# A change to a kernel

A Trainium2 kernel in raw Bass. Each change is traced through the code before it is run; then its result is given, and at the end why.

## The inputs

The reference program's inputs, by name, type and shape:

~~~text
L0_attn_x: float32 [32, 256, 128]
L0_attn_w_qkv: float32 [384, 128]
L0_attn_w_out: float32 [128, 128]
L0_attn_b_out: float32 [128]
L0_attn_random_features: float32 [64, 8]
L0_ffn_wqkv: float32 [2, 128, 1536]
L0_ffn_q_scale: float32 [2, 64]
L0_ffn_k_scale: float32 [2, 64]
L0_ffn_wo: float32 [2, 512, 128]
L0_ffn_ln_g: float32 [2, 128]
L0_ffn_ln_b: float32 [2, 128]
L0_ffn_w1: float32 [2, 128, 682]
L0_ffn_b1: float32 [2, 682]
L0_ffn_w2: float32 [2, 341, 128]
L0_ffn_b2: float32 [2, 128]
~~~

## The kernel

This version passes the check below. Parts that the changes do not touch are left out, as marked.

~~~python
from contextlib import ExitStack
import numpy as np
import concourse.bass as bass
from concourse import mybir
F32 = mybir.dt.float32
BF16 = mybir.dt.bfloat16
ALU = mybir.AluOpType
ACT = mybir.ActivationFunctionType
AX = mybir.AxisListType
P = 128
TPB = 2
ROWS = 257
HEADS_A, DIM_A, FEAT = 16, 8, 64
GH = 8
HEADS, DH, WIN = 8, 64, 64
# ... lines 16 to 36 left out
    before = np.where(i > j, MASKED, 0.0)
    odd = np.concatenate([before, own], 1)
    even = np.concatenate([own, before], 1)
    first = np.concatenate([own, np.full((WIN, WIN), MASKED)], 1)
    both = [np.concatenate([first, odd], 0), np.concatenate([even, odd], 0)]
# ... lines 42 to 55 left out
def build(nc, x, w_qkv, w_out, b_out, rf, wqkv, q_scale, k_scale, wo, ln_g, ln_b, w1, b1, w2, b2, out,
          upto=5):
    B, N, D = x.shape
    assert N == TPB * P and D == P
    L, _, QKV = wqkv.shape
    INNER = QKV // 3
    HID = w2.shape[1]
    HC = (HID + P - 1) // P
# ... lines 64 to 71 left out
    with ExitStack() as ctx:
# ... lines 73 to 78 left out
        ident = sb("ident", [P, P])
# ... lines 80 to 93 left out
        bout = sb("bout", [P, D])
# ... lines 95 to 105 left out
        bank = [pairs[n // 2][:, 512 * (n % 2):512 * (n % 2) + 512] for n in range(8)]
# ... lines 107 to 110 left out
        zero_out = sem("zero_out")
# ... lines 112 to 117 left out
        def load(eng, dst, src):
            eng.dma_start(dst, src).then_inc(w_in, 16)
            n_w[0] += 16
        def load_late(eng, dst, src):
            eng.dma_start(dst, src).then_inc(late_in, 16)
            n_late[0] += 16
        block = ctx.enter_context(nc.Block())
        def setup_sync(sp):
            for b in range(2):
                sp.dma_start(xa[:, b], x[b:b + 1].rearrange("b (t p) d -> p (b t) d", p=P)).then_inc(A[f"x_in{b}"], 16)
# ... lines 128 to 134 left out
        def late_loads(sp, part):
            if not 0 <= part <= 2 * L:
                return
            if part == 0:
                for n in range(2 * L):
                    sp.dma_start(y_d[n][:, 0, :], zrow[:, :]).then_inc(zero_out, 16)
                load_late(sp, tabs[:].rearrange("p a t d -> p (a t d)"), tabs_c.ap() if hasattr(tabs_c, "ap") else tabs_c)
                load_late(sp, masks_f[:].rearrange("p t d -> p (t d)"), mask_c.ap() if hasattr(mask_c, "ap") else mask_c)
                load_late(sp, wqkv_s[:], wqkv.rearrange("l p n -> p l n"))
                load_late(sp, w1_s[:], w1.rearrange("l p n -> p l n"))
                return
            l = (part - 1) // 2
            if part % 2 == 1:
                load_late(sp, wo_s[:, l], wo[l].rearrange("(c p) d -> p c d", p=P))
                for c in range(HC):
                    load_late(sp, w2_s[0:HW[c], l, c, :], w2[l, c * P:c * P + HW[c], :])
                    for g in range(2):
                        with nc.allow_non_contiguous_dma(reason="a bias, once"):
                            load_late(sp, b1_s[0:HW[c], l, g, c:c + 1],
                                      b1[l, g * HID + c * P:g * HID + c * P + HW[c]].rearrange("(p a) -> p a", a=1))
            else:
                with nc.allow_non_contiguous_dma(reason="a gain and a bias, once"):
                    load_late(sp, lngb[:, l, 0:1], ln_g[l].rearrange("(p a) -> p a", a=1))
                    load_late(sp, lngb[:, l, 1:2], ln_b[l].rearrange("(p a) -> p a", a=1))
                load_late(sp, b2_s[:, l, :], b2[l:l + 1, :].broadcast_to([P, D]))
                for s, src in enumerate((q_scale, k_scale)):
                    load_late(sp, scales[:, 2 * l + s, 0, :], src[l:l + 1, :].broadcast_to([P, DH]))
                    load_late(sp, scales[:, 2 * l + s, 1, 0:DH // 2],
                              src[l:l + 1, DH // 2:DH].broadcast_to([P, DH // 2]))
                    load_late(sp, scales[:, 2 * l + s, 1, DH // 2:DH],
                              src[l:l + 1, 0:DH // 2].broadcast_to([P, DH // 2]))
        def setup_gpsimd(pool):
            nc.gpsimd.memset(ident[:], 0.0).then_inc(set_c, 1)
            pool.wait_ge(set_c, 1)
            nc.gpsimd.affine_select(out=ident[:], in_=ident[:], compare_op=ALU.not_equal, fill=1.0, base=0,
                                    pattern=[[-1, P]], channel_multiplier=1).then_inc(set_c, 1)
            nc.gpsimd.memset(half_neg[:], -0.5).then_inc(set_c, 1)
        def setup_vector(dve):
# ... lines 173 to 176 left out
            nc.vector.tensor_copy(ident_b[:], ident[:]).then_inc(set_done, 1)
            dve.wait_ge(w_in, n_w[0])
            nc.vector.tensor_copy(rf_rep[:], rf_raw[:].unsqueeze(1).broadcast_to([FEAT, P // DIM_A, DIM_A])
# ... lines 180 to 184 left out
            nc.vector.tensor_tensor(rfa[:].rearrange("p (h f) -> p h f", f=FEAT),
                                    bank[4][:, 0:FEAT].unsqueeze(1).broadcast_to([P, 4, FEAT]),
                                    hones[:, P:P + 4].unsqueeze(2).broadcast_to([P, 4, FEAT]), ALU.mult
                                    ).then_inc(set_done, 1)
            dve.wait_ge(set_done, 2 + 1 + 5)
            nc.vector.tensor_tensor(rfx[:], rfa[:], rfn[:], ALU.add).then_inc(set_done, 1)
        N_SET = 2 + 1 + 6
        N_LATE = N_SET + 1 + 4 * L
        def setup_late(dve, part):
            if part == 0:
                dve.wait_ge(late_in, n_late[0])
                nc.vector.tensor_copy(masks[:], masks_f[:]).then_inc(set_done, 1)
            elif part in range(1, L + 1):
                l = part - 1
                for a in range(4):
                    s = scales[:, 2 * l + a // 2, a % 2, :].unsqueeze(1).broadcast_to([P, TPB, DH])
                    nc.vector.tensor_tensor(ltab[:, l, a], tabs[:, a], s, ALU.mult).then_inc(set_done, 1)
        def late_done(eng):
            eng.wait_ge(set_done, N_LATE)
            eng.wait_ge(late_in, n_late[0])
        def setup_tensor(pe):
            pe.wait_ge(set_c, 2)
            pe.wait_ge(w_in, n_w[0])
            for c in range(4):
                nc.tensor.transpose(bank[c][:, 0:P], wq_raw[:, c, :], ident[:]).then_inc(set_ps, 1)
            pe.wait_ge(set_rf, 1)
            nc.tensor.transpose(bank[4][:, 0:FEAT], rf_rep[:].rearrange("f r d -> f (r d)"), ident[0:FEAT, 0:FEAT]
                                ).then_inc(set_ps, 1)
        def setup_done(eng):
            eng.wait_ge(set_done, N_SET)
            eng.wait_ge(set_c, 3)
            eng.wait_ge(w_in, n_w[0])
        kvb = sb("kvb", [P, 2, 4, 2, 32])
        vaug = sb("vaug", [P, 2, TPB, GH, 2, 16])
        nrm = sb("nrm", [P, 2 * N])
        a_yo = sb("a_yo", [P, 2, TPB, D])
# ... lines 221 to 223 left out
        xa = sa("xa", [P, 2, TPB, D])
        a_st = sa("a_st", [P, TPB, 6])
        a_mv = sa("a_mv", [P, TPB, 2])
        a_ve = sa("a_ve", [P, TPB])
        a_rs = sa("a_rs", [P, TPB])
        a_xn = sa("a_xn", [P, TPB, D])
        a_xT = sa("a_xT", [P, 2, N])
        qkT = sa("qkT", [P, 2 * N])
        qkm = sa("qkm", [P, 2, 2 * N])
        xn2 = sa("xn2", [P, 2, 2, 2, N])
        a_sq = sa("a_sq", [P, 2 * N])
        kf = sa("kf", [P, TPB, 2 * GH * FEAT])
        qf = sa("qf", [P, GH, N])
        a_rd = sa("a_rd", [P, N])
        a_oT = sa("a_oT", [P, N])
        a_exp = sa("a_exp", [P, 1])
        a_y = sa("a_y", [P, 2, TPB, D])
        xr = sa("xr", [P, 2, TPB, D])
        a_y2 = sa("a_y2", [P, TPB, D])
        a_rr = sa("a_rr", [P, N])
        a_kvT = sa("a_kvT", [P, N])
        a_st2, a_st3 = (sa(f"a_st{k}", [P, TPB, 6]) for k in (2, 3))
        a_mv2, a_mv3 = (sa(f"a_mv{k}", [P, TPB, 2]) for k in (2, 3))
# ... lines 247 to 253 stand in the diff
        FT = 2 * TPB
        f_h = sb("f_h", [P, 2, FT, D])
        f_y = sb("f_y", [P, 2, FT, D])
        f_x1 = sb("f_x1", [P, 2, FT, D])
        f_st = sb("f_st", [P, FT, 6])
        f_mv = sb("f_mv", [P, FT, 2])
        f_ve = sb("f_ve", [P, FT])
        f_rs = sb("f_rs", [P, FT])
        f_xn = sb("f_xn", [P, FT, D])
        f_hT = sb("f_hT", [P, 2, FT * P])
        f_g = sb("f_g", [P, HC, FT * P])
        f_u = sb("f_u", [P, 2, HC, FT * P])
        f_yb = sb("f_yb", [P, 2, FT, D])
        f_yn = sb("f_yn", [P, 2, FT, D])
# ... lines 268 to 271 left out
        f_ln = sb("f_ln", [P, FT, D])
        f_o = sb("f_o", [P, 2, FT, D])
        hs = sb("hs", [P, 2, TPB, D])
        yt = sb("yt", [P, 2, TPB, D])
        hT = sb("hT", [P, TPB, P])
        sq = sb("sq", [P, 2 * INNER])
# ... lines 278 to 289 left out
        ve = sb("ve", [P, 2, HEADS, DH])
# ... lines 291 to 297 left out
        yn = sb("yn", [P, 2, TPB, D])
        T = {k: sem("T_" + k) for k in (
            "h_in0", "h_in1", "y_in0", "y_in1", "ve0", "ve1", "hT_ps", "hT", "q_ps", "k_ps", "v_ps", "qs", "ks", "v",
            "ss", "ssm", "rr", "qm", "qrot", "km", "ka", "krot", "qT_ps", "qT", "kT_ps", "kT", "s_ps", "mx", "nb",
            "pe", "po", "le", "lo", "ne", "no", "pe_ps", "po_ps", "pTe", "pTo", "o_ps", "oT", "w_ps", "yn",
            "out0", "out1")}
        G = {k: sem("F_" + k) for k in (
            "in0", "in1", "y_in0", "y_in1", "x1_in0", "x1_in1", "st", "mv", "ve", "rs", "xn", "hT_ps", "hT", "g_ps", "a_ps", "g", "u", "yb", "w_ps", "yn",
            "st2", "mv2", "ve2", "rs2", "ln", "o", "out0", "out1")}
        def until(eng, s, v):
            if isinstance(v, int) and v <= 0:
                return
            eng.wait_ge(s, v)
        def apart(eng):
            eng.sem_inc(passed, 1)
        def inv_std(pool, ve, rs, mv, stats_ready, v, ve_sem, rs_sem):
            until(pool, stats_ready, v)
            apart(pool)
            nc.gpsimd.tensor_scalar(ve, mv, EPS_LN, None, ALU.add).then_inc(ve_sem, 1)
            pool.wait_ge(ve_sem, v)
            nc.gpsimd.tensor_tensor(rs, ve, half_neg[:, 0:ve.shape[-1]], ALU.pow).then_inc(rs_sem, 1)
        def stats(dve, src, st, mv, tiles, st_sem, v, mv_sem):
            for t in range(tiles):
                nc.vector.bn_stats(st[:, t, :], src[:, t, :]).then_inc(st_sem, 1)
            dve.wait_ge(st_sem, v)
            apart(dve)
# ... lines 324 to 329 stand in the diff
        class Stages:
            def __init__(self, i):
                def held(d):
                    return not isinstance(i, int) or 0 <= i - d < B
                self.load, self.pre, self.next, self.ahead = held(-4), held(-3), held(-2), held(-1)
                self.now, self.behind, self.tail, self.last = held(0), held(1), held(2), held(3)
        def steps(eng, step, between=None):
            def one(i, odd=True):
                step(i, Stages(i), odd=odd)
                if between and isinstance(i, int):
                    between(i)
            for i in range(-4, 6):
                one(i)
            with eng.Fori(6, B - 5, 2) as i:
                one(i, odd=False)
                one(i + 1, odd=True)
            for i in range(B - 4, B + 1):
                one(i)
        def par_of(i, odd):
            return i % 2 if isinstance(i, int) else int(odd)
# ... lines 350 to 356 stand in the diff
                n = i - 1
                until(sp, A["x1"], n - 1)
                sp.dma_start(xr[:, 1 - p], x[bass.ds(n, 1)].rearrange("b (t p) d -> p (b t) d", p=P)
                             ).then_inc(A[f"xr_in{1 - p}"], 16)
            if on.last and part in (None, 1):
                n = i - 3
                sp.wait_ge(A["x1"], n + 1)
                sp.dma_start(x1_d[bass.ds(n, 1)].rearrange("b (t p) d -> p (b t) d", p=P), a_x1[:, 1 - p]
                             ).then_inc(A[f"out{1 - p}"], 16)
                sp.wait_ge(A["yo"], n + 1)
                sp.dma_start(y_d[0][bass.ds(n, 1), 1:ROWS, :].rearrange("b (t p) d -> p (b t) d", p=P),
                             a_yo[:, 1 - p]).then_inc(A[f"out{1 - p}"], 16)
        def a_pool(pool, i, on, odd=True, part=None):
# ... lines 370 to 372 left out
            if on.last and part in (None, 1):
                pool.wait_ge(A["yn"], n + 1)
                pool.wait_ge(A[f"xr_in{1 - p}"], 16 * half_count(n))
                until(pool, A[f"out{1 - p}"], 32 * (half_count(n) - 1))
                nc.gpsimd.tensor_tensor(a_x1[:, 1 - p], a_y2[:], xr[:, 1 - p], ALU.add).then_inc(A["x1"], 1)
            if on.tail and part in (None, 1):
                inv_std(pool, a_ve2[:], a_rs2[:], a_mv2[:, :, 1], A["mv2"], k + 1, A["ve2"], A["rs2"])
            if on.last and part in (None, 2):
                inv_std(pool, a_ve3[:], a_rs3[:], a_mv3[:, :, 1], A["mv3"], n + 1, A["ve3"], A["rs3"])
            if on.pre:
                inv_std(pool, a_ve[:], a_rs[:], a_mv[:, :, 1], A["mv"], i + 4, A["ve"], A["rs"])
            if on.ahead:
                pool.wait_ge(A["sq"], i + 2)
                until(pool, A["xn2"], 2 * i + 2)
                for a in range(2):
                    j = nc.gpsimd.tensor_tensor(qkm[:, a], qkT[:],
                                                hones[:, P + 4 + a:P + 5 + a].broadcast_to([P, 2 * N]), ALU.mult)
                j.then_inc(A["qkm"], 1)
            if on.last and part in (None, 3):
                pool.wait_ge(A["rs3"], n + 1)
                apart(pool)
                for t in range(TPB):
                    j = nc.gpsimd.tensor_scalar(a_yo[:, 1 - p, t, :], a_x1[:, 1 - p, t, :], a_mv3[:, t, 0:1],
                                                a_rs3[:, t:t + 1], ALU.subtract, ALU.mult)
                j.then_inc(A["yo"], 1)
        def a_act(act, i, on, odd=True):
            p = par_of(i, odd)
            n = i - 1
            if on.behind:
# ... lines 402 to 406 left out
            if on.now:
                act.wait_ge(A["ss_ps"], i + 1)
                until(act, A["xn2"], 2 * i)
                nc.scalar.activation(nrm[:], bank[4][:], ACT.Sqrt).then_inc(A["nrm"], 1)
                act.wait_ge(A["v_ps"], i + 1)
                until(act, A["kvT_ps"], i - 1)
                for t in range(TPB):
                    e = nc.scalar.copy(vaug[:, p, t, :, 0, :],
                                       bank[6][:, N + t * P:N + (t + 1) * P].rearrange("p (j e) -> p j e", e=16))
# ... lines 416 to 424 left out
            if on.ahead:
                act.wait_ge(A["qk_ps"], i + 2)
                nc.scalar.activation(a_sq[:], bank[4][:], ACT.Square)
                until(act, A["qkm"], i + 1)
                nc.scalar.copy(qkT[:], bank[4][:]).then_inc(A["sq"], 1)
            if on.next:
                act.wait_ge(A["xT_ps"], i + 3)
                until(act, A["v_ps"], i + 1)
                nc.scalar.copy(a_xT[:, p], bank[6][:, 0:N]).then_inc(A["xT"], 1)
        def a_pe(pe, i, on, odd=True):
# ... lines 435 to 437 left out
            if on.behind:
                pe.wait_ge(A["kf"], 2 * n + 2)
                for a in range(2):
                    for c in range(4):
                        r = slice(32 * c, 32 * c + 32)
                        m = nc.tensor.matmul(bank[c][:, a * N:(a + 1) * N], rfx[r, a * P:(a + 1) * P],
                                             xn2[r, 1 - p, a, 0, :], start=True, stop=True)
                m.then_inc(A["qf_ps"], 1)
            if on.behind:
# ... lines 447 to 451 left out
                            j = 2 * c + r
                            m = nc.tensor.matmul(bank[5][32 * c:32 * c + 32, r * P:(r + 1) * P],
                                                 vaug[:, 1 - p, t, j].rearrange("p a e -> p (a e)"),
                                                 kf[:, t, j * P:(j + 1) * P],
                                                 start=(t == 0), stop=(t == TPB - 1))
                m.then_inc(A["kvT_ps"], 1)
# ... lines 458 to 475 stand in the diff
                until(pe, A["v"], i)
                for t in range(TPB):
                    m = nc.tensor.matmul(bank[6][:, N + t * P:N + (t + 1) * P], a_xT[:, p, t * P:(t + 1) * P],
                                         wT[:, 2, :], start=True, stop=True)
                m.then_inc(A["v_ps"], 1)
            if on.ahead:
                pe.wait_ge(A["xT"], i + 2)
                until(pe, A["nrm"], i + 1)
                for c in range(2):
                    m = nc.tensor.matmul(bank[4][:, c * N:(c + 1) * N], wT[:, c, :], a_xT[:, 1 - p], start=True, stop=True)
                m.then_inc(A["qk_ps"], 1)
            if on.now:
                until(pe, A["qf"], 2 * i)
                for a in range(2):
                    pe.wait_ge(A["xn2"], 2 * i + a + 1)
                    for t in range(TPB):
                        for c in range(4):
                            r = slice(32 * c, 32 * c + 32)
                            m = nc.tensor.matmul(bank[c][:, t * N + a * P:t * N + (a + 1) * P],
# ... lines 495 to 497 left out
            if on.behind:
                pe.wait_ge(A["kv"], n + 1)
                pe.wait_ge(A["qf"], 2 * n + 2)
                if on.tail:
                    pe.wait_ge(A["y"], k + 1)
                for a in range(2):
                    for r in range(2):
                        for c in range(4):
                            m = nc.tensor.matmul(bank[7][32 * c:32 * c + 32, a * N:(a + 1) * N], kvb[:, a, c, r, :],
                                                 qf[:, 2 * c + r, :], start=(r == 0), stop=(r == 1))
                m.then_inc(A["o_ps"], 1)
            if on.next:
                pe.wait_ge(A["rs_xn"], i + 3)
                until(pe, A["xT"], i + 2)
                until(pe, A["v"], i + 1)
                for t in range(TPB):
                    m = nc.tensor.transpose(bank[6][:, t * P:(t + 1) * P], a_xn[:, t, :], ident[:])
                m.then_inc(A["xT_ps"], 1)
        def a_dve(dve, i, on, odd=True, part=None):
            p = par_of(i, odd)
            n = i - 1
            k = i - 2
            l = i - 3
            if on.tail and part in (None, 0):
                dve.wait_ge(A["o_ps"], k + 1)
# ... lines 523 to 541 stand in the diff
                kv = bank[5][:, N:N + 32 * GH].rearrange("p (r c a h e) -> p c r a h e", c=4, r=2, a=2, h=2)
                for h in range(2):
                    for r in range(2):
                        j = nc.vector.tensor_copy(
                            kvb[64 * h:64 * h + 64, :, :, r, 16 * r + 8 * h:16 * r + 8 * h + 8],
                            kv[64 * h:64 * h + 64, :, r, :, h, :].rearrange("p c a e -> p a c e"))
                j.then_inc(A["kv"], 1)
            if on.now:
                dve.wait_ge(A["nrm"], i + 1)
                dve.wait_ge(A["qkm"], i + 1)
                until(dve, A["qf_ps"], i - 1)
                for a in range(2):
# ... lines 554 to 559 stand in the diff
                for t in range(TPB):
                    j = normal(a_y2, a_y[:, 1 - p], a_mv2, a_rs2, t)
                j.then_inc(A["yn"], 1)
            if on.next:
                dve.wait_ge(A["rs"], i + 3)
                until(dve, A["xT_ps"], i + 2)
                for t in range(TPB):
# ... lines 567 to 586 stand in the diff
            def __init__(self, l, i, p, s, lag):
                back, self.t = divmod(s - lag, 2)
                self.end = 2 * B * (l + 1)
                self.b = i + back
                self.live = not isinstance(i, int) or 0 <= self.b < B
                self.p = (p + back) % 2
                self.n = l * B + self.b
                self.x = 2 * self.n + self.t
                self.l = l
        def swapped(on, src, dst, l, a, t):
            s4 = src.rearrange("p (h c d) -> p h c d", c=2, d=DH // 2)[:, :, ::-1, :]
            d4 = dst.rearrange("p (h c d) -> p h c d", c=2, d=DH // 2)
            sin = ltab[:, l, a + 1, t, :].rearrange("p (c d) -> p c d", c=2).unsqueeze(1).broadcast_to(
                [P, HEADS, 2, DH // 2])
            return on.tensor_tensor(d4, s4, sin, ALU.mult)
        def straight(on, src, dst, l, a, t):
            cos = ltab[:, l, a, t, :].unsqueeze(1).broadcast_to([P, HEADS, DH])
            return on.tensor_tensor(dst.rearrange("p (h d) -> p h d", d=DH), src.rearrange("p (h d) -> p h d", d=DH),
                                    cos, ALU.mult)
        def passed_tile(eng, s, X, d):
            v = X.x + d + 1
            until(eng, s, min(v, X.end) if isinstance(v, int) else v)
        def t_sync(sp, l, i, p):
            def stored(b):
                if l == 0:
                    sp.wait_ge(A[f"out{b % 2}"], 32 * half_count(b))
                else:
                    m = b // 2
                    sp.wait_ge(G[f"out{m % 2}"], 32 * (M // 2) * (l - 1) + 32 * half_count(m))
            def load_h(b, q):
                n = l * B + b
                if isinstance(b, int) and b < 2:
                    stored(b)
                until(sp, T["hT_ps"], 2 * n - 2)
                for c, row in ((0, 1), (1, 0)):
                    sp.dma_start(hs[:, q, :, 64 * c:64 * c + 64],
                                 y_d[2 * l][bass.ds(b, 1), row:row + N, 64 * c:64 * c + 64].rearrange(
                                     "b (t p) d -> p (b t) d", p=P)).then_inc(T[f"h_in{q}"], 16)
            def load_y(b, q):
                until(sp, T["yn"], 2 * (l * B + b) - 2)
                sp.dma_start(yt[:, q], y_d[2 * l][bass.ds(b, 1), 1:ROWS, :].rearrange(
                    "b (t p) d -> p (b t) d", p=P)).then_inc(T[f"y_in{q}"], 16)
            def store(b, q):
                sp.wait_ge(T["yn"], 2 * (l * B + b) + 2)
                sp.dma_start(y_d[2 * l + 1][bass.ds(b, 1), 1:ROWS, :].rearrange("b (t p) d -> p (b t) d", p=P),
                             yn[:, q]).then_inc(T[f"out{q}"], 16)
            def early_values(X):
                if not X.live:
                    return
                sp.wait_ge(T["v"], X.x + 1)
                apart(sp)
                until(sp, T["o_ps"], 2 * X.n - 2)
                r = 64 * (1 - X.t)
                sp.dma_start(ve[r:r + 64, X.p], vt[r:r + 64, X.p, X.t]).then_inc(T[f"ve{X.p}"], 16)
            def held(b):
                return not isinstance(i, int) or 0 <= b < B
            if held(i + 1):
                load_h(i + 1, 1 - p)
            early_values(Tile(l, i, p, 0, 2))
            early_values(Tile(l, i, p, 1, 2))
            if held(i):
                load_y(i, p)
            if held(i - 2):
                store(i - 2, p)
        def t_pool(pool, l, i, p, s):
            def power(X):
# ... lines 653 to 656 left out
                apart(pool)
# ... lines 658 to 661 left out
            def norm_k(X):
# ... lines 663 to 667 left out
                nc.gpsimd.tensor_tensor(krot[:, X.t, :].rearrange("p (h d) -> p h d", d=DH),
                                        ka[:, X.t, :].rearrange("p (h d) -> p h d", d=DH),
                                        rr[:, 2 * X.p + X.t, HEADS:].unsqueeze(2).broadcast_to([P, HEADS, DH]),
                                        ALU.mult).then_inc(T["krot"], 1)
# ... lines 672 to 689 left out
        def t_act(act, l, i, p, s):
            def squares_k(X):
# ... lines 692 to 695 left out
                nc.scalar.activation(sq[:, INNER:], k_bank(X)[:], ACT.Square).then_inc(T["ks"], 1)
# ... lines 697 to 702 left out
            def values(X):
                if not X.live:
                    return
                act.wait_ge(T["v_ps"], X.x + 1)
# ... lines 707 to 720 left out
            def squares_q(X):
# ... lines 722 to 725 left out
                nc.scalar.activation(sq[:, 0:INNER], q_bank(X)[:], ACT.Square).then_inc(T["qs"], 1)
# ... lines 727 to 760 left out
        def t_dve(dve, l, i, p, s):
# ... lines 762 to 767 left out
            def sums(X):
# ... lines 769 to 773 left out
                nc.vector.tensor_reduce(ss[:, 2 * X.p + X.t, :], sq[:].rearrange("p (h d) -> p h d", d=DH), AX.X,
                                        ALU.add).then_inc(T["ss"], 1)
# ... lines 776 to 782 left out
            def add_k(X):
# ... lines 784 to 787 left out
                nc.vector.tensor_tensor(ka[:, X.t, :], m1k[:], m2k[:], ALU.add).then_inc(T["ka"], 1)
            def add_q(X):
# ... lines 790 to 793 left out
                nc.vector.tensor_tensor(qrot[:, X.t, :], m1q[:], m2q[:], ALU.add).then_inc(T["qrot"], 1)
            def minus_peak(X):
# ... lines 796 to 799 left out
                nc.vector.scalar_tensor_tensor(
                    out=nb[:, X.t].rearrange("p (e j) -> p e j", e=2), in0=mx[:].rearrange("p (e j) -> p e j", e=2),
                    scalar=-1.0, in1=rr[:, 2 * X.p + X.t, 0:HEADS].rearrange("p (j e) -> p e j", e=2),
                    op0=ALU.mult, op1=ALU.mult).then_inc(T["nb"], 1)
# ... lines 804 to 822 left out
            def residual(X):
                if not X.live:
                    return
                if X.t == 0:
                    dve.wait_ge(T[f"y_in{X.p}"], 16 * half_count(X.n))
                    until(dve, T[f"out{X.p}"], 16 * (half_count(X.n) - 1))
                dve.wait_ge(T["w_ps"], X.x + 1)
                nc.vector.tensor_tensor(yn[:, X.p, X.t, :], yt[:, X.p, X.t, :], bank[5][:, 0:D], ALU.add
                                        ).then_inc(T["yn"], 1)
# ... lines 832 to 847 left out
        def t_pe(pe, l, i, p, s):
            def turn(src, b, into):
                for j in range(4):
                    m = nc.tensor.transpose(b[:, j * P:(j + 1) * P], src[:, j * P:(j + 1) * P], ident[:])
                m.then_inc(into, 1)
            def project_v(X):
# ... lines 854 to 856 left out
                if at(X, 0):
                    if l == 0:
                        pe.wait_ge(A["y"], B)
                    else:
                        pe.wait_ge(G["yn"], M * l)
                nc.tensor.matmul(v_bank(X)[:], hT[:, X.t, :], wqkv_s[:, l, 2 * INNER:],
                                 start=True, stop=True).then_inc(T["v_ps"], 1)
            def turn_h(X):
                if not X.live:
                    return
                pe.wait_ge(T[f"h_in{X.p}"], 32 * half_count(X.n))
                until(pe, T["yn"], X.x - 4)
                nc.tensor.transpose(bank[5][:, 0:P], hs[:, X.p, X.t, :], ident[:]).then_inc(T["hT_ps"], 1)
            def turn_odd(X):
                if not X.live:
                    return
                pe.wait_ge(T["no"], X.x + 1)
                passed_tile(pe, T["kT"], X, 1)
                if isinstance(X.x, int) and X.x + 1 >= X.end:
                    pe.wait_ge(T["pTo"], X.x)
                turn(pr[:, 1].rearrange("p j n -> p (j n)"), bank[3], T["po_ps"])
# ... lines 878 to 903 left out
            def project_q(X):
# ... lines 905 to 907 left out
                if at(X, 0) and l > 0:
                    pe.wait_ge(G["yn"], M * l - 1)
# ... lines 910 to 918 left out
            def turn_even(X):
# ... lines 920 to 923 left out
                if isinstance(X.x, int) and X.x + 1 >= X.end:
# ... lines 925 to 932 left out
            def out_project(X):
# ... lines 934 to 937 left out
                if isinstance(X.x, int) and X.x + 4 >= X.end:
                    pe.wait_ge(T["yn"], X.x)
                for c in range(4):
                    m = nc.tensor.matmul(bank[5][:, 0:D], oT[:, X.t, c, :], wo_s[:, l, c, :],
                                         start=(c == 0), stop=(c == 3))
                m.then_inc(T["w_ps"], 1)
            def weigh(X):
# ... lines 945 to 949 left out
                if X.t == 1:
                    pe.wait_ge(T[f"ve{X.p}"], 32 * half_count(X.n))
# ... lines 952 to 987 left out
        M = B // 2
        A_BANK = (4, 5, 1)
        FIRST, REST = range(2), range(2, HC)
        def f_sync(sp, l, i, odd=False):
# ... lines 992 to 1003 left out
        def f_sync_y(sp, l, i, odd=False):
# ... lines 1005 to 1024 left out
        def f_store(sp, l, i, odd=False):
            p = par_of(i, odd)
            m = l * M + i
            src, ready = (f_o, "o") if l == L - 1 else (f_yn, "yn")
# ... lines 1029 to 1039 left out
        def f_pool(pool, l, i, odd=False):
# ... lines 1041 to 1043 left out
        def f_pool_bias(pool, l, i, odd=False):
            p = par_of(i, odd)
            m = l * M + i
            pool.wait_ge(G[f"y_in{p}"], 32 * (M // 2 * l) + 32 * half_count(i))
            until(pool, G["yn"], m - 1)
            nc.gpsimd.tensor_tensor(f_yb[:, p], f_y[:, p], b2_s[:, l, :].unsqueeze(1).broadcast_to([P, FT, D]),
                                    ALU.add).then_inc(G["yb"], 1)
        def f_pool_end(pool, l, i, odd=False):
            if l == L - 1:
# ... lines 1053 to 1055 left out
                pool.wait_ge(G[f"x1_in{p}"], 32 * half_count(i))
                until(pool, G[f"out{p}"], 32 * (M // 2 * l) + 32 * (half_count(i) - 1))
                nc.gpsimd.tensor_tensor(f_o[:, p], f_ln[:], f_x1[:, p], ALU.add).then_inc(G["o"], 1)
        def f_act(act, l, i, odd=False):
            m = l * M + i
            for c in range(HC):
                w = HW[c]
                act.wait_ge(G["g_ps"], HC * m + c + 1)
# ... lines 1064 to 1066 left out
        def f_dve_stats(dve, l, i, odd=False):
# ... lines 1068 to 1072 left out
        def f_dve_in(dve, l, i, odd=False):
            p = par_of(i, odd)
            m = l * M + i
            dve.wait_ge(G["rs"], m + 1)
# ... lines 1077 to 1079 left out
            j.then_inc(G["xn"], 1)
        def f_dve_turned(dve, l, i, odd=False):
            p = par_of(i, odd)
            m = l * M + i
            dve.wait_ge(G["hT_ps"], m + 1)
            until(dve, G["a_ps"], HC * (m - 1))
            nc.vector.tensor_scalar(f_hT[:, p, :], bank[0][:], lngb[:, l, 0:1], lngb[:, l, 1:2], ALU.mult, ALU.add
                                    ).then_inc(G["hT"], 1)
        def f_dve_gate(dve, l, i, chunks, odd=False):
            p = par_of(i, odd)
            m = l * M + i
            until(dve, G["w_ps"], m - 1)
            for c in chunks:
                w = HW[c]
                dve.wait_ge(G["g"], HC * m + c + 1)
                dve.wait_ge(G["a_ps"], HC * m + c + 1)
                nc.vector.scalar_tensor_tensor(out=f_u[0:w, p, c, :], in0=bank[A_BANK[c]][0:w, :],
                                               scalar=b1_s[0:w, l, 0, c:c + 1], in1=f_g[0:w, c, :],
                                               op0=ALU.add, op1=ALU.mult).then_inc(G["u"], 1)
        def f_dve_out(dve, l, i, odd=False):
            p = par_of(i, odd)
            m = l * M + i
            dve.wait_ge(G["yb"], m + 1)
            dve.wait_ge(G["w_ps"], m + 1)
            if l < L - 1:
                until(dve, G[f"out{p}"], 32 * (half_count(i) - 1) + 32 * (M // 2 * l))
            elif isinstance(i, int) and i < 2:
                until(dve, G[f"out{p}"], 32 * (M // 2 * l))
            nc.vector.tensor_tensor(f_yn[:, p].rearrange("p t d -> p (t d)"), f_yb[:, p].rearrange("p t d -> p (t d)"),
                                    bank[6 + p][:], ALU.add).then_inc(G["yn"], 1)
            if l == L - 1:
                dve.wait_ge(G["yn"], m + 1)
                until(dve, G["rs2"], i)
                stats(dve, f_yn[:, p], f_st2, f_mv2, FT, G["st2"], FT * (i + 1), G["mv2"])
        def f_dve_last(dve, l, i, odd=False):
            if l == L - 1:
# ... lines 1116 to 1121 left out
        def f_pe_turn(pe, l, i, odd=False):
            m = l * M + i
            pe.wait_ge(G["xn"], m + 1)
            until(pe, G["hT"], m)
            for t in range(FT):
                j = nc.tensor.transpose(bank[0][:, t * P:(t + 1) * P], f_xn[:, t, :], ident[:])
            j.then_inc(G["hT_ps"], 1)
        def f_pe_up(pe, l, i, chunks, odd=False):
            p = par_of(i, odd)
            m = l * M + i
            pe.wait_ge(G["hT"], m + 1)
            for c in chunks:
                w = HW[c]
                k = HC * m + c
# ... lines 1136 to 1138 left out
                until(pe, G["u"], k - HC + 1)
                if isinstance(i, int) and i == 0 and c == 1:
                    pe.wait_ge(T["yn"], 2 * B * (l + 1))
                nc.tensor.matmul(bank[A_BANK[c]][0:w, :], w1_s[:, l, c * P:c * P + w], f_hT[:, p, :],
                                 start=True, stop=True).then_inc(G["a_ps"], 1)
        def f_pe_down(pe, l, i, odd=False):
            p = par_of(i, odd)
            m = l * M + i
            pe.wait_ge(G["u"], HC * (m + 1))
            until(pe, G["yn"], m - 1)
            for t in range(FT):
                for c in range(HC):
                    j = nc.tensor.matmul(bank[6 + p][:, t * P:(t + 1) * P], f_u[0:HW[c], p, c, t * P:(t + 1) * P],
                                         w2_s[0:HW[c], l, c, :], start=(c == 0), stop=(c == HC - 1))
            j.then_inc(G["w_ps"], 1)
        def f_step(parts, i, odd):
            for f, d in parts:
# ... lines 1156 to 1168 stand in the diff
                if l == 0:
                    a_end(k)
                elif k == 1:
                    f_end(l - 1)
            return ahead
        A1, A2 = Stages(B + 1), Stages(B + 2)
        @block.sync
        def _(sp):
            def parts(l):
                return ((lambda i, **k: f_sync(sp, l, i, **k), 3), (lambda i, **k: f_sync_y(sp, l, i, **k), 2),
                        (lambda i, **k: f_store(sp, l, i, **k), -1))
            def slot(l):
                def one(i, p, s):
                    if s == 0:
                        t_sync(sp, l, i, p)
                return one
            def a_end(k):
                if k == 1:
                    a_sync(sp, B, Stages(B), odd=False, part=1)
                if k == 3:
                    a_sync(sp, B + 1, A1, odd=True)
                if k == 7:
                    a_sync(sp, B + 2, A2, odd=False)
                    for p in range(2):
                        sp.wait_ge(A[f"out{p}"], 16 * B)
            def f_end(l):
                f_step(parts(l), M, False)
                for p in range(2):
                    sp.wait_ge(G[f"out{p}"], 32 * (M // 2) * (l + 1))
            def behind(l):
                def one(k):
                    if k == -2:
                        for p in range(2):
                            sp.wait_ge(T[f"out{p}"], 16 * (B // 2 * l + 4))
                        f_step(parts(l), -3, True)
                        f_step(parts(l), -2, False)
                    if k == 0:
# ... lines 1206 to 1220 stand in the diff
            def parts(l):
                return ((lambda i, **k: f_pool(pool, l, i, **k), 2), (lambda i, **k: f_pool_bias(pool, l, i, **k), 1),
                        (lambda i, **k: f_pool_end(pool, l, i, **k), -1))
            def slot(l):
                return lambda i, p, s: t_pool(pool, l, i, p, s)
            def a_end(k):
                if k in (1, 2, 3):
                    a_pool(pool, B + 1, A1, odd=True, part=k)
                if k in (2, 5, 6):
                    a_pool(pool, B + 2, A2, odd=False, part=(2, 5, 6).index(k) + 1)
            def f_end(l):
                f_step(parts(l), M, False)
            def behind(l):
                def one(k):
                    if k in (1, 2):
                        f_step(parts(l), k - 3, k == 2)
# ... lines 1237 to 1239 left out
            steps(pool, lambda *a, **k: a_pool(pool, *a, **k))
            late_done(pool)
            for l in range(L):
                t_slots(pool, slot(l), seam(pool, l, a_end, f_end), behind(l))
                f_steps(pool, parts(l))
            f_end(L - 1)
        @block.scalar
        def _(act):
            def parts(l):
                return ((lambda i, **k: f_act(act, l, i, **k), 0),)
# ... lines 1250 to 1252 left out
            steps(act, lambda *a, **k: a_act(act, *a, **k))
            late_done(act)
            for l in range(L):
                t_slots(act, slot(l), lambda k: None, lambda k: None)
                f_steps(act, parts(l))
        @block.vector
        def _(dve):
            def parts(l):
                return ((lambda i, **k: f_dve_gate(dve, l, i, FIRST, **k), 0),
                        (lambda i, **k: f_dve_stats(dve, l, i, **k), 2), (lambda i, **k: f_dve_turned(dve, l, i, **k), 1),
                        (lambda i, **k: f_dve_out(dve, l, i, **k), -1), (lambda i, **k: f_dve_in(dve, l, i, **k), 2),
                        (lambda i, **k: f_dve_gate(dve, l, i, REST, **k), 0),
                        (lambda i, **k: f_dve_last(dve, l, i, **k), -1))
            def slot(l):
                return lambda i, p, s: t_dve(dve, l, i, p, s)
# ... lines 1268 to 1275 stand in the diff
                def one(k):
                    if k in (1, 2):
                        f_step(parts(l), k - 3, k == 2)
                return one
            setup_vector(dve)
            setup_done(dve)
            steps(dve, lambda *a, **k: a_dve(dve, *a, **k), lambda i: setup_late(dve, i - (B - 4)))
            late_done(dve)
            for l in range(L):
                t_slots(dve, slot(l), seam(dve, l, a_end, f_end), behind(l))
                f_steps(dve, parts(l))
            f_end(L - 1)
        @block.tensor
        def _(pe):
            def parts(l):
                return ((lambda i, **k: f_pe_up(pe, l, i, FIRST, **k), 0), (lambda i, **k: f_pe_down(pe, l, i, **k), -1),
                        (lambda i, **k: f_pe_turn(pe, l, i, **k), 1), (lambda i, **k: f_pe_up(pe, l, i, REST, **k), 0))
            def slot(l):
                return lambda i, p, s: t_pe(pe, l, i, p, s)
            def a_end(k):
                if k == 1:
                    a_pe(pe, B + 1, A1, odd=True)
            def f_end(l):
                f_step(parts(l), M, False)
            def behind(l):
                def one(k):
                    if k == 2:
                        f_step(parts(l), -1, True)
# ... lines 1304 to 1306 left out
            steps(pe, lambda *a, **k: a_pe(pe, *a, **k))
            late_done(pe)
            for l in range(L):
                t_slots(pe, slot(l), seam(pe, l, a_end, f_end), behind(l))
                f_steps(pe, parts(l))
            f_end(L - 1)
# ... lines 1313 to 1331 left out
~~~

## The check

Each version is built for the chip and then run in the instruction-level simulator with its race detector on. The run must end, and the outputs must be finite and agree with the reference within bounds. A version can fail by a data race, a semaphore race, a deadlock, NaN or inf, wrong values, a read of memory that it has not written, or a refusal by the build. The simulator fills memory that was never written with NaN and refuses most reads of bytes that still belong to an earlier tile.

## Change 1, to the kernel above

~~~diff
--- before.py
+++ after.py
@@ -247,7 +247,7 @@
         a_ve2, a_ve3, a_rs2, a_rs3 = (sa(k, [P, TPB]) for k in ("a_ve2", "a_ve3", "a_rs2", "a_rs3"))
         a_x1 = sa("a_x1", [P, 2, TPB, D])
         A = {k: sem("A_" + k) for k in (
-            "x_in0", "x_in1", "st", "mv", "ve", "rs", "xn", "xT_ps", "xT", "qk_ps", "v_ps", "sq", "v", "ss_ps",
+            "x_in0", "x_in1", "st", "mv", "ve", "rs", "xT_ps", "xT", "qk_ps", "v_ps", "sq", "v", "ss_ps",
             "ss", "nrm", "qkm", "xn2", "kf_ps", "kf", "qf_ps", "qf", "kv_ps", "kv", "o_ps", "rd", "o", "oT_ps", "oT", "w_ps",
             "y", "xr_in0", "xr_in1", "kvT_ps", "kvT", "rs_xn", "mv2", "mv3", "st2", "ve2", "rs2", "yn", "x1", "st3", "ve3", "rs3", "yo", "out0", "out1")}
         only_a.close()
@@ -324,6 +324,13 @@
             for t in range(tiles):
                 i = nc.vector.bn_aggr(mv[:, t, :], st[:, t, :])
             i.then_inc(mv_sem, 1)
+        def moments(src, st, st_sem):
+            for t in range(TPB):
+                nc.vector.bn_stats(st[:, t, :], src[:, t, :]).then_inc(st_sem, 1)
+        def merged(st, mv, mv_sem):
+            for t in range(TPB):
+                i = nc.vector.bn_aggr(mv[:, t, :], st[:, t, :])
+            i.then_inc(mv_sem, 1)
         def normal(dst, src, mv, rs, t):
             return nc.vector.tensor_scalar(dst[:, t, :], src[:, t, :], mv[:, t, 0:1], rs[:, t:t + 1],
                                            ALU.subtract, ALU.mult)
@@ -350,7 +357,7 @@
         def a_sync(sp, i, on, odd=True, part=None):
             p = par_of(i, odd)
             if on.load and not (isinstance(i, int) and i < -2):
-                until(sp, A["xn"], i + 3)
+                until(sp, A["rs_xn"], i + 3)
                 sp.dma_start(xa[:, p], x[bass.ds(i + 4, 1)].rearrange("b (t p) d -> p (b t) d", p=P)
                              ).then_inc(A[f"x_in{p}"], 16)
             if on.behind and part in (None, 0):
@@ -458,18 +465,18 @@
             if on.now:
                 pe.wait_ge(A["sq"], i + 1)
                 nc.tensor.matmul(bank[4][:], hones[:, 0:P], a_sq[:], start=True, stop=True).then_inc(A["ss_ps"], 1)
+            if on.behind:
+                pe.wait_ge(A["kvT"], n + 1)
+                for r in range(2):
+                    m = nc.tensor.transpose(bank[5][:, N + r * P:N + (r + 1) * P], a_kvT[:, r * P:(r + 1) * P],
+                                            ident[:])
+                m.then_inc(A["kv_ps"], 1)
             if on.tail:
                 pe.wait_ge(A["o"], k + 1)
                 for t in range(TPB):
                     m = nc.tensor.matmul(bank[7][:, t * P:(t + 1) * P], a_oT[:, t * P:(t + 1) * P],
                                          wT[:, 3, :], start=True, stop=True)
                 m.then_inc(A["w_ps"], 1)
-            if on.behind:
-                pe.wait_ge(A["kvT"], n + 1)
-                for r in range(2):
-                    m = nc.tensor.transpose(bank[5][:, N + r * P:N + (r + 1) * P], a_kvT[:, r * P:(r + 1) * P],
-                                            ident[:])
-                m.then_inc(A["kv_ps"], 1)
             if on.now:
                 if on.ahead:
                     pe.wait_ge(A["xT"], i + 2)
@@ -523,19 +530,18 @@
                 nc.vector.tensor_scalar(a_rd[:], bank[7][:, N:2 * N], EPS_A, None, ALU.add).then_inc(A["rd"], 1)
                 dve.wait_ge(A["rd"], 2 * k + 1)
                 nc.vector.reciprocal(a_rr[:], a_rd[:]).then_inc(A["rd"], 1)
-                dve.wait_ge(A["rd"], 2 * k + 2)
-                until(dve, A["w_ps"], k)
-                nc.vector.tensor_tensor(a_oT[:], bank[7][:, 0:N], a_rr[:], ALU.mult).then_inc(A["o"], 1)
             if on.behind:
                 dve.wait_ge(A["kvT_ps"], n + 1)
                 until(dve, A["kv_ps"], n)
                 nc.vector.tensor_copy(a_kvT[:], bank[5][:, 0:N]).then_inc(A["kvT"], 1)
-            if on.tail and part in (None, 1):
-                dve.wait_ge(A["w_ps"], k + 1)
-                if on.last:
-                    until(dve, A["yn"], l)
-                nc.vector.tensor_tensor(a_y[:, p], bank[7][:, 0:N].rearrange("p (t d) -> p t d", d=D),
-                                        bout[:].unsqueeze(1).broadcast_to([P, TPB, D]), ALU.add).then_inc(A["y"], 1)
+            if on.tail and part in (None, 0):
+                dve.wait_ge(A["rd"], 2 * k + 2)
+                until(dve, A["w_ps"], k)
+                nc.vector.tensor_tensor(a_oT[:], bank[7][:, 0:N], a_rr[:], ALU.mult).then_inc(A["o"], 1)
+            if on.pre:
+                dve.wait_ge(A[f"x_in{1 - p}"], 16 * half_count(i + 3))
+                until(dve, A["rs"], i + 3)
+                moments(xa[:, 1 - p], a_st, A["st"])
             if on.behind:
                 dve.wait_ge(A["kv_ps"], n + 1)
                 until(dve, A["o_ps"], n)
@@ -554,6 +560,12 @@
                     nc.vector.scalar_tensor_tensor(out=xn2[:, p, a].rearrange("p q n -> p (q n)"), in0=nrm[:],
                                                    scalar=hones[:, P + 5 - a:P + 6 - a], in1=qkm[:, a],
                                                    op0=ALU.mult, op1=ALU.add).then_inc(A["xn2"], 1)
+            if on.tail and part in (None, 1):
+                dve.wait_ge(A["w_ps"], k + 1)
+                if on.last:
+                    until(dve, A["yn"], l)
+                nc.vector.tensor_tensor(a_y[:, p], bank[7][:, 0:N].rearrange("p (t d) -> p t d", d=D),
+                                        bout[:].unsqueeze(1).broadcast_to([P, TPB, D]), ALU.add).then_inc(A["y"], 1)
             if on.last and part in (None, 1):
                 dve.wait_ge(A["rs2"], l + 1)
                 until(dve, A["x1"], l)
@@ -567,20 +579,29 @@
                     j = normal(a_xn, xa[:, p], a_mv, a_rs, t)
                     if t == TPB - 1:
                         j.then_inc(A["rs_xn"], 1)
-                dve.wait_ge(A["rs_xn"], i + 3)
-                dve.sem_inc(A["xn"], 1)
             if on.tail and part in (None, 1):
                 dve.wait_ge(A["y"], k + 1)
                 until(dve, A["rs2"], k)
-                stats(dve, a_y[:, p], a_st2, a_mv2, TPB, A["st2"], 2 * (k + 1), A["mv2"])
+                moments(a_y[:, p], a_st2, A["st2"])
             if on.last and part in (None, 2):
                 dve.wait_ge(A["x1"], l + 1)
                 until(dve, A["yo"], l)
-                stats(dve, a_x1[:, 1 - p], a_st3, a_mv3, TPB, A["st3"], 2 * (l + 1), A["mv3"])
+                moments(a_x1[:, 1 - p], a_st3, A["st3"])
             if on.pre:
-                dve.wait_ge(A[f"x_in{1 - p}"], 16 * half_count(i + 3))
-                until(dve, A["rs"], i + 3)
-                stats(dve, xa[:, 1 - p], a_st, a_mv, TPB, A["st"], 2 * (i + 4), A["mv"])
+                dve.wait_ge(A["st"], 2 * (i + 4))
+                until(dve, A["rs_xn"], i + 3)
+            if on.tail and part in (None, 1):
+                dve.wait_ge(A["st2"], 2 * (k + 1))
+                until(dve, A["yn"], k)
+            if on.last and part in (None, 2):
+                dve.wait_ge(A["st3"], 2 * (l + 1))
+            apart(dve)
+            if on.tail and part in (None, 1):
+                merged(a_st2, a_mv2, A["mv2"])
+            if on.pre:
+                merged(a_st, a_mv, A["mv"])
+            if on.last and part in (None, 2):
+                merged(a_st3, a_mv3, A["mv3"])
         def half_count(n):
             return n // 2 + 1
         class Tile:
@@ -1156,13 +1177,15 @@
                 k = i + d
                 if not (isinstance(k, int) and not 0 <= k < M):
                     f(k, odd=odd ^ (d % 2 == 1))
-        def f_steps(eng, parts):
+        def f_steps(eng, parts, ahead_of_last=lambda: None):
             for i in range(0, 3):
                 f_step(parts, i, i % 2 == 1)
             with eng.Fori(3, M - 4, 2) as i:
                 f_step(parts, i, True)
                 f_step(parts, i + 1, False)
             for i in range(M - 3, M):
+                if i == M - 1:
+                    ahead_of_last()
                 f_step(parts, i, i % 2 == 1)
         def seam(eng, l, a_end, f_end):
             def ahead(k):
@@ -1206,15 +1229,19 @@
                         f_step(parts(l), -1, True)
                 return one
             setup_sync(sp)
-            steps(sp, lambda i, on, **k: a_sync(sp, i, on, part=0 if isinstance(i, int) and i == B else None, **k),
-                  lambda i: late_loads(sp, i))
-            sp.wait_ge(zero_out, 16 * 2 * L)
+            def a_step(i, on, **k):
+                if isinstance(i, int) and i == B:
+                    sp.wait_ge(zero_out, 16 * 2 * L)
+                    t_sync(sp, 0, -1, 1)
+                    a_sync(sp, i, on, part=0, **k)
+                else:
+                    a_sync(sp, i, on, **k)
+            steps(sp, a_step, lambda i: late_loads(sp, i))
             for l in range(L):
-                t_sync(sp, l, -1, 1)
                 t_slots(sp, slot(l), seam(sp, l, a_end, f_end), behind(l))
                 for p in range(2):
                     sp.wait_ge(T[f"out{p}"], 8 * B * (l + 1))
-                f_steps(sp, parts(l))
+                f_steps(sp, parts(l), lambda: t_sync(sp, l + 1, -1, 1) if l + 1 < L else None)
             f_end(L - 1)
         @block.gpsimd
         def _(pool):
@@ -1268,8 +1295,8 @@
             def a_end(k):
                 if k < 3:
                     a_dve(dve, B + 1, A1, odd=True, part=k)
-                if k in (2, 3):
-                    a_dve(dve, B + 2, A2, odd=False, part=k - 1)
+                if k in (2, 4):
+                    a_dve(dve, B + 2, A2, odd=False, part=k // 2)
             def f_end(l):
                 f_step(parts(l), M, False)
             def behind(l):
~~~

### Trace

1. The diff, hunk by hunk.
- Semaphore `A["xn"]` is removed.
- New helpers `moments` (`bn_stats`, +1 per tile) and `merged` (`bn_aggr`, +1 once) split `stats`.
- `a_sync`: the reload of `xa[:, p]` waits on `A["rs_xn"]` at `i + 3`.
- `a_pe`: the `kv_ps` transposes (bank 5) move ahead of the `w_ps` matmuls (bank 7).
- `a_dve`: the `a_kvT` copy precedes `a_oT`; `moments(xa[:, 1 - p], a_st)` moves up; the `a_y` add moves behind `xn2`.
- `a_dve` end: `stats` becomes `moments`, waits on `st`, `st2`, `st3`, `rs_xn`, `yn`, one `apart`, three `merged`.
- `f_steps` gains `ahead_of_last`, called before step `M - 1`.
- Sync: `t_sync(sp, 0, -1, 1)` moves into step `B`; `t_sync(sp, l + 1, -1, 1)` moves ahead of the last F step.
- Vector `a_end`: step `B + 2` runs part 1 at k = 2 and part 2 at k = 4.

2. Reload of `xa`. At step i the DMA writes batch i + 4 over batch i + 2. `rs_xn` rises once per `on.next` step; step i normalises batch i + 2 and brings it to i + 3. At i = -2 the wait is 1, met by `normal` of batch 0. `moments` of that batch finished earlier through `st`, `mv`, `rs`. The old `xn` mirrored this count, so the values agree.

3. Cycle between PE and DVE? PE order: `kvT_ps`, `ss_ps`, `kv_ps` (needs `kvT`), `w_ps` (needs `o`), later `o_ps`. DVE order: `rd`, `kvT` (needs `kvT_ps`), `o` (needs `w_ps >= k`, previous step), `kv` (needs `kv_ps`), `xn2`, `y` (needs `w_ps`). PE's `o_ps` needs `kv` and `y`; `y` needs `w_ps`, which PE issues earlier. `xn2` waits on `nrm` and `qkm`, neither of which depends on `y` of this step. No printed wait closes a loop.

4. Bank 5. The copy reads `bank[5][:, 0:N]`; the transposes wait `A["kvT"] >= n + 1`. The previous `kvb` copy read `N:` one step before. Its completion is carried by `pe.wait_ge(A["kv"], n + 1)` ahead of `o_ps` in that previous step. The waits before the `kvT_ps` matmuls (lines 447 to 451) are left out.

5. Bank 7. `w_ps` writes after `A["o"] >= k + 1`; the `a_oT` product itself waited `rd >= 2k + 2`, so the read of `N:2N` is finished. The `a_y` add waits `w_ps >= k + 1`, and `o_ps` waits `y >= k + 1`. Both moved instructions carry their waits along.

6. `a_st` and `a_mv`. At i = -3: `moments` waits `x_in1`... `par_of(-3)` is 1, so `1 - p` = 0: `x_in0 >= 16`, reading `xa[:, 0]`, batch 0. `st` reaches 2 = `2 * (i + 4)`. Does the new `bn_stats` overwrite `a_st` under the previous `bn_aggr`? `until(dve, A["rs"], i + 3)` implies `mv >= i + 3`, the previous `merged`. `merged` rewrites `a_mv`, read by `normal` of batch i + 2 in the same step; `until(dve, A["rs_xn"], i + 3)` is that instruction's increment. Pool's read of `a_mv[:, :, 1]` lies behind the same `rs` wait.

7. `a_st2`, `a_mv2`, `a_y`. `moments` waits `y >= k + 1` and `rs2 >= k`. `merged` overwrites `a_mv2`, read by `normal(a_y2, ...)` for l = k - 1, which brings `yn` to k; `until(dve, A["yn"], k)` matches. At i = 2, k = 0 the wait is skipped, with no earlier reader. The write of `a_y[:, p]` keeps `until(dve, A["yn"], l)`.

8. `a_st3`, `a_mv3`. `until(dve, A["yo"], l)` stands before `moments` and covers Pool's reads of `a_mv3` and the earlier `bn_aggr` (through `mv3`, `rs3`). Pool's `x1` needs `yn` of this DVE step, issued earlier; Pool's `inv_std` waits on `mv2`, `mv3`, `mv` follow `x1`. The order resolves.

9. Seam. DVE runs step `B + 1` parts 0, 1, 2 at k = 0, 1, 2, then `B + 2` part 1 at k = 2 and part 2 (`4 // 2`) at k = 4. Pool issues the `x1` that part 2 needs at k = 2. Pool's `mv3` wait is at k = 5, after 4. Whether `ahead` is called with k = 4 is in `t_slots`, left out; Sync uses 3 and 7, Pool 5 and 6.

10. `t_sync(sp, 0, -1, 1)` at step B. Only `load_h(0, 0)` is live; the `Tile`s have b = -2. It waits `A["out0"] >= 32`, long past, and `zero_out >= 32 * L` covers row 0. `t_sync` and `M` are defined before the Sync block is traced. The destination `hs` comes from `sb`; the `sa` tiles are released by `only_a.close()` before `hs` is allocated. Does `hs` lie on bytes that stage A still uses at step B? The allocations after the close start with `f_h` (4096 B), `f_y`, `f_x1`, and so on. Stage A up to `a_exp`: `xa` 2048, `a_xn` 1024, `a_xT` 2048, `qkT` 2048, `qkm` 4096, `xn2` 8192, `a_sq` 2048, `kf` 8192, `qf` 8192, `a_rd` 1024, `a_oT` 1024, small ones about 84: about 40020. Then `a_y` 2048, `xr` 2048, `a_y2`, `a_rr`, `a_kvT` 1024 each, small ones about 160, `a_x1` 2048: about 49400 in all. Before `hs`: 12288 + 160 + `f_xn` 2048 + `f_hT` 4096 + `f_g` 2048·HC + `f_u` 4096·HC + 8192 + `f_ln` 2048 + `f_o` 4096. `A_BANK` has three entries, so HC = 3 gives 18432; the sum is 51360, plus lines 268 to 271. So `hs` starts above 49400, past the stage-A bytes, if the allocator reuses them in order.

11. `t_sync(sp, l + 1, -1, 1)` ahead of F step `M - 1`. `stored(0)` waits `G["out0"] >= 32 * (M // 2) * l + 32`, the store of pair 0 of layer l, issued at F step 1. `until(sp, T["hT_ps"], 2 * n - 2)` with n = (l + 1)B covers slot 0's last reader, batch (l + 1)B - 2, whose tiles bring the count to 2n - 2. No wait needs a later Sync instruction. The lambda is called inside the same loop trip, so `l` is current.

12. Semaphore races on DMA counters. `h_in0` gets its two increments only after PE consumed the previous pair, as the `hT_ps` wait shows. `A["out0"]`, `G["out0"]` waits keep their values, met earlier in program order; the Trainium skill, DMA: Bandwidth & Descriptors, warns that shared counters can fill from later DMAs. `stored(0)` at 32 now comes while later stores are issued, yet Pool's `until(pool, A[f"out{1 - p}"], ...)` had already seen 32 before any later store was enabled. `f_store`'s waits are left out.

13. Weighing. No printed access lacks an order, and no printed cycle exists. The riskiest new access is the early DMA into `hs[:, 0]` during stage A, closed by the byte sum of step 10 and `sp.wait_ge(zero_out, 16 * 2 * L)`; next is `merged(a_st, a_mv, ...)`, closed by `until(dve, A["rs_xn"], i + 3)`. A residual risk is a race or cycle at the seam in unprinted lines. The forecast is a pass.

Verdict before the run: it passes the check (chance of passing: 66 in 100).

### Result

The version failed with a data race.

~~~text
PsumBankConflict: PSUM bank conflict (core 0): PE WRITE(banks4) and the earlier DVE READ(banks4) both use PSUM bank 5, partitions 0-31, and nothing orders them: the earlier instruction is DVE instruction #1985 and engine PE is only synchronized with DVE instructions through #1983.
Prior Instruction I-5748 : DVE TensorScalarPtr wait:S[F_a_ps]>=47 out=[dt.float32@f_u_set+2048:[[3072, 128], [1, 512]]] in=[dt.float32@banks4_set+512:[[1024, 128], [1, 512]], dt.float32@b1_s_set+1:[[12, 128], [1, 1]], dt.float32@f_g_set+512:[[1536, 128], [1, 512]]] op0=AluOpType.add reverse0=False op1=AluOpType.mult reverse1=False apply_transpose=False is_tensor_scalar_addr=False is_scalar_tensor_tensor=True is_tensor_tensor_scan=False negate_second_output=False  update:S[F_u]++1
Current Instruction I-9622 :  PE Matmult wait:S[T_yn]>=60 out=[dt.float32@banks4_set+512:[[1024, 128], [1, 128]]] in=[dt.float32@ident_set:[[128, 128], [1, 128]], dt.float32@hs_set:[[512, 128], [1, 128]]] start_tensor_calc=True stop_tensor_calc=True is_transpose=True tile_size=(128, 128) tile_position=(0, 0)  update:S[T_hT_ps]++1
~~~

## Trying a fix

The message names a DVE read of bank 5 (`F_a_ps` >= 47) and a later PE transpose of `hs` into it (`T_yn` >= 60), with PE synchronized only through #1983. With HC = 3, 47 = 3·15 + 2: `f_dve_gate`, m = 15, c = 1, bank `A_BANK[1]`. `X.x - 4` = 60 makes the writer tile 64: `turn_h`, layer 1, first tile. `turn_h` waits for `h_in` and old `T["yn"]`, never for the gate. Earlier, `t_sync` followed all of `f_steps`, so `h_in` likely carried `f_store`'s wait on `G["yn"]` (left out). The `ahead_of_last` call issues the load before that store. A repair must make PE itself wait; delaying the load would undo the change. `G["yn"]` at `M * l - 1` suffices: DVE's step M - 1 runs `FIRST` gates before `f_dve_out` of M - 2. In layer 0, PE's `A["kv"]` wait already covers bank 5.

~~~diff
--- before.py
+++ after.py
@@ -887,4 +887,6 @@
                     return
                 pe.wait_ge(T[f"h_in{X.p}"], 32 * half_count(X.n))
+                if l > 0 and isinstance(X.x, int) and X.x == 2 * B * l:
+                    pe.wait_ge(G["yn"], M * l - 1)
                 until(pe, T["yn"], X.x - 4)
                 nc.tensor.transpose(bank[5][:, 0:P], hs[:, X.p, X.t, :], ident[:]).then_inc(T["hT_ps"], 1)
~~~

The wait reaches 15 at `f_dve_out` of pair 14, behind the bank 5 read of pair 15 in DVE's order, so the transpose is ordered. That output needs only PE work of F step M - 1, issued before the seam, so no cycle is seen; `project_q` waits for the same count. Later `yn` increments follow on the same engine. The remaining risk is another left-out access that leaned on the old load order. Chance of passing: 85 in 100.

The patched version passed the check.

The run confirms that the wait on `G["yn"]` closes the fault and builds no deadlock; the patched version was not run on a chip. It cures it with slightly more order than needed: the first transpose also waits for `f_dve_out` of pair `M - 2`. The early load stays. "needs only PE work" is false: `f_dve_out` also waits for Pool's `yb` and an earlier store. "A repair must make PE itself wait" is too strict: a wait on Sync ahead of the load would order PE through `h_in0`, and would take back only that early load, not the whole change. That the old load stood behind a `yn` wait in `f_store` rests on left-out lines 1029 to 1039; the printed `ready` only names the semaphore.

## Why change 1 failed

The rule: PE is ordered behind a DVE read if a PE wait needs that read's own increment or that of a later compute instruction in DVE's program, directly or through waits on other engines. PE's nearest own wait, `until(pe, G["u"], k - HC + 1)`, reaches only 45.

The results on a chip could be wrong (not run): the transpose can overwrite unread columns, and the Trainium skill, PSUM — Partial Sum Buffer, states that two engines on one bank and quadrant at once raise an error and corrupt reads.

The trace in hindsight. Step 11 examined the right hunk and concluded "No wait needs a later Sync instruction.", which settles deadlock alone. It checked the load's source and its destination slot, and assumed that the load's position on Sync ordered nothing else. It never followed `h_in0` to its consumer, `turn_h`, which writes bank 5.

The printed code showed the hazard: `A_BANK = (4, 5, 1)` puts chunk 1 in bank 5, and `turn_h` has no `G` wait, while `project_v` and `project_q` wait on `G["yn"]` at the layer seam. PE's wait for `u` at `HC * (m + 1)` for the last pair comes only in `f_end`. Step 4 covered bank 5 within stage A alone.

Step 13's "No printed access lacks an order" is false, and it ranked the early `hs` DMA at step B as riskiest instead. The byte sums of step 10, about 49400 and 51360, recount correctly.

To carry over. When a DMA moves earlier in its issuing engine's program, list the waits it no longer stands behind, then follow its completion semaphore to each consumer. Check every PSUM bank or buffer that the DMA or its consumer touches against the earlier accesses that those waits had ordered.
